# A change to a kernel

A Trainium2 kernel in raw Bass. Each change is traced through the code before it is run; then its result is given, and at the end why.

## The inputs

From the reference program:

~~~python
kernel_name = 'mk_gnn_resnorm_d2_gnn_r64_2a4d6d'
~~~

The reference program's inputs, by name, type and shape:

~~~text
x: float32 [512, 512]
src: int32 [16384]
dst: int32 [16384]
edge_attr_8: float32 [16384, 8]
edge_type_2: int32 [16384]
L0_gnn_Wq: float32 [512, 512]
L0_gnn_bq: float32 [512]
L0_gnn_Wk: float32 [512, 512]
L0_gnn_bk: float32 [512]
L0_gnn_Wv: float32 [512, 512]
L0_gnn_bv: float32 [512]
L0_gnn_Wo: float32 [512, 512]
L0_gnn_bo: float32 [512]
L0_gnn_ln1_g: float32 [512]
L0_gnn_ln1_b: float32 [512]
L0_gnn_ln2_g: float32 [512]
L0_gnn_ln2_b: float32 [512]
L0_gnn_W1: float32 [512, 1024]
L0_gnn_b1: float32 [1024]
L0_gnn_W2: float32 [1024, 512]
L0_gnn_b2: float32 [512]
L1_gnn_basis1: float32 [30, 512, 512]
L1_gnn_att1: float32 [2, 30]
L1_gnn_gate_w1: float32 [2, 512, 1]
L1_gnn_root1: float32 [512, 512]
L1_gnn_bias1: float32 [512]
L1_gnn_basis2: float32 [30, 512, 512]
L1_gnn_att2: float32 [2, 30]
L1_gnn_gate_w2: float32 [2, 512, 1]
L1_gnn_root2: float32 [512, 512]
L1_gnn_bias2: float32 [512]
~~~

## The kernel

This version passes the check below. Parts that the changes do not touch are left out, as marked.

~~~python
from contextlib import ExitStack
import concourse.bass as bass
from concourse import mybir
F32, BF16, F16 = mybir.dt.float32, mybir.dt.bfloat16, mybir.dt.float16
I32, U32 = mybir.dt.int32, mybir.dt.uint32
ALU = mybir.AluOpType
ACT = mybir.ActivationFunctionType
AX = mybir.AxisListType.X
RMAX = bass.bass_isa.ReduceOp.max
P = 128
N = 512
C = 512
# ... lines 13 to 20 stand in the diff
EC = EDGES // P
# ... lines 22 to 32 stand in the diff
RHS_W = UW * BIN
GROUPS = 4
BP = GROUPS * BASES
TILE_ROWS = 4
TILES = C // GROUPS // TILE_ROWS
RING = 4
NO_EDGE = 2.0 ** 100
# ... lines 40 to 46 stand in the diff
    return start, end - step + 1, step
def build(nc, x, src, dst, etype, attr, cols, rows, wq, wk, wv, wo, w1, w2, basis, att, gates, roots, out):
    edge_rows = nc.dram_tensor("edge_rows", (NS * P, FIELDS), F32).ap()
    w_rows = nc.dram_tensor("w_rows", (2, TYPES * GROUPS, P, C), F32).ap()
    ctx = ExitStack()
    with ctx:
        def sb(name, shape, dt=F32):
            return ctx.enter_context(nc.sbuf_tensor(name, shape, dt))
        def sem(name):
            return ctx.enter_context(nc.semaphore(name))
        dense = sb("dense", [P, NC * NM * N])
        mats = dense[:, :].rearrange("p (c a r) -> p c a r", c=NC, a=NM)
        qk = sb("qk", [P, 2 * H * N])
        q_t = qk[:, 0:H * N].rearrange("p (h n) -> p h n", h=H)
        k_t, heads_t = (qk[:, a * N:(a + NC) * N].rearrange("p (c n) -> p c n", c=NC) for a in (H, H + NC))
        v1 = sb("v1", [P, NC, H // 2, 3, D])
        x0 = sb("x0", [P, NC, C])
        ring = sb("ring", [P, RING, TILE_ROWS * C])
        wrows = sb("wrows", [P, 2, 2, C])
        pool_mem = sb("pool_mem", [P, 7200])
# ... lines 67 to 80 stand in the diff
        colv = sb("colv", [P, 4 * 6 + 8])
        bq_scaled = sb("bq_scaled", [P, NC])
        stats = sb("stats", [P, NC, 6])
        mv = sb("mv", [P, NC, 2])
        rstd = sb("rstd", [P, NC])
# ... lines 86 to 92 stand in the diff
            for s in shape:
                n *= s
            size = n * (2 if dt in (BF16, F16) else 4) // 4
            v = base[:, start:start + size]
            v = v if dt == F32 else v.bitcast(dt)
            if len(shape) == 2:
                v = v.rearrange("p (a b) -> p a b", a=shape[0])
# ... lines 100 to 111 stand in the diff
        attr_sb, at = carve(pool_mem, at, [EC, H])
# ... lines 113 to 143 stand in the diff
        none_t, none = probs, ring[:, 3, :].rearrange("p (c n) -> p c n", c=NC)
        row4 = wrows[:, :, :, :].rearrange("p a b n -> p (a b) n")
        wo_sb = ring[:, 0, :].rearrange("p (c n) -> p c n", c=NC)
        w1_sb = ring[:, 1:3, :].rearrange("p a n -> p (a n)").rearrange("p (c n) -> p c n", c=NC)
        w2_sb, root_a, w_a = mats[:, :, 0:2], mats[:, :, 2], mats[:, :, 3:5]
        w_b, root_b = mats[:, :, 5:7], mats[:, :, 7]
        z2, z2_t, x1 = q_t[:, 0:4], q_t[:, 4:8], k_t
        h1_t = exps[:, :, :, :].rearrange("p a c n -> p (a c) n")
        msgs, (junk, at) = exps, carve(pool_mem, H * N, [2, N])
# ... lines 153 to 177 stand in the diff
        score_mm, max_ready, exp_done = sem("score_mm"), sem("max_ready"), sem("exp_done")
        exp_mm, prob_done, value_mm, head_done = (sem(n) for n in (
            "exp_mm", "prob_done", "value_mm", "head_done"))
        late_in, wo_in, w1_in, w2_in = sem("late_in"), sem("wo_in"), sem("w1_in"), sem("w2_in")
        wa_in, wb_in = sem("wa_in"), sem("wb_in")
        x1_mm, gates_in = sem("x1_mm"), sem("gates_in")
        z2_ready, z2_mm, z2_ev = sem("z2_ready"), sem("z2_mm"), sem("z2_ev")
        h1_mm, h1_ev, x2_mm = sem("h1_mm"), sem("h1_ev"), sem("x2_mm")
        y_ready, y_mm, y_ev = sem("y_ready"), sem("y_mm"), sem("y_ev")
        gate_ready, gate_ev = sem("gate_ready"), sem("gate_ev")
# ... lines 188 to 198 stand in the diff
            for layer in range(2):
                rows_of = basis[layer].rearrange("b (g i) o -> (b g) (i o)", g=GROUPS)
                to = w_rows[layer].rearrange("g (m j) o -> g m j o", j=TILE_ROWS)
                def load_tiles(m):
                    for k in range(RING):
                        sp.wait_ge(basis_mm, m + (layer * TILES + k + 1))
                        sp.dma_start(ring[0:BP, k, :], rows_of[:, bass.ds((m + k) * (TILE_ROWS * C), TILE_ROWS * C)])\
                          .then_inc(basis_in[k], 16)
                def store_rows(m):
                    for half in range(2):
                        sp.wait_ge(basis_ev, m + (layer * TILES + 2 * half + 2 + EV0))
                        for j in range(TILE_ROWS):
                            sp.dma_start(to[:, bass.ds(m + 2 * half, 2), j, :],
                                         wrows[32 * j:32 * j + TYPES * GROUPS, half, :, :]).then_inc(w_out[half], 16)
# ... lines 213 to 226 left out
            for layer, (w_to, root_to, w_done) in enumerate(((w_a, root_a, wa_in), (w_b, root_b, wb_in))):
                sp.wait_ge(prob_done, (5, 8)[layer] * NC)
                for c in range(NC):
                    sp.dma_start(w_to[:, c], w_rows[layer].rearrange("(t c) p n -> p c t n", t=TYPES)[:, c]).then_inc(w_done, 16)
                sp.dma_start(root_to, roots[layer].rearrange("(c p) n -> p c n", p=P)).then_inc(w_done, 16)
            sp.wait_ge(head_done, H)
            sp.dma_start(gate_rows, gates.unsqueeze(0).to_broadcast([P, 2 * TYPES, C])).then_inc(gates_in, 16)
            for c in range(NC):
                sp.wait_ge(out_ready, c + 1)
                sp.dma_start(out[c * P:(c + 1) * P, :], g1_out[:, c, :]).then_inc(out_done, 16)
            sp.wait_ge(out_done, 16 * NC)
        @block.gpsimd
        def _(pool):
            pool.iota(iota_bin[:, :], [[1, NBIN]], base=0, channel_multiplier=0,
# ... lines 241 to 247 stand in the diff
                               pattern=[[-1, P]], channel_multiplier=1).then_inc(consts, 1)
# ... lines 249 to 271 stand in the diff
                pool.tensor_copy(stage_idx[:, half, :], edge_idx[:, bass.ds(j, 8)]).then_inc(staged, 1)
                pool.tensor_copy(stage_row[:, half, :, :], fields[:, bass.ds(j, 8), :]).then_inc(staged, 1)
                pool.wait_ge(staged, n)
                pool.sem_inc(stage_go, 1)
                for k in range(8):
                    pool.indirect_dma_start(
                        out=edge_rows, out_offset=bass.IndirectOffsetOnAxis(ap=stage_idx[:, half, k:k + 1], axis=0),
# ... lines 279 to 303 stand in the diff
            act.sem_inc(basis_ev, EV0)
            def roots_of_variance(n):
                for c in range(NC):
                    act.wait_ge(var_ready, NC * n + c + 1)
                    act.activation(rstd[:, c:c + 1], rstd[:, c:c + 1], ACT.Sqrt).then_inc(std_ready, 1)
            def basis_rows(half, n, turn):
                if turn is not None:
                    act.wait_ge(w_out[half], turn)
# ... lines 312 to 317 stand in the diff
            for c in range(NC):
                act.activation(z_t[:, c, :], ps[:, c, :], ACT.Identity, scale=colv[:, c:c + 1],
# ... lines 320 to 345 stand in the diff
            for k in range(STEPS):
                h, r = divmod(k, NC)
                act.wait_ge(max_ready, k + 1)
                if h >= 2:
                    act.wait_ge(exp_mm, NC * (h - 1))
                act.activation(exps[:, h % 2, r, :], ps[:, r, :], ACT.Exp, scale=-1.0,
                               bias=neg_max[:, h, r:r + 1]).then_inc(exp_done, 1)
            roots_of_variance(1)
            act.wait_ge(z2_mm, NC)
            for c in range(NC):
                act.activation(z2_t[:, c, :], ps[:, c, :], ACT.Identity, scale=colv[:, 16 + c:17 + c],
                               bias=colv[:, 20 + c:21 + c]).then_inc(z2_ev, 1)
# ... lines 358 to 361 left out
            for layer in range(2):
                to, done, ev = ((y_t, y_mm, y_ev), (g1_t, g1_mm, g1_ev))[layer]
# ... lines 364 to 366 left out
                act.wait_ge(gate_ready, layer + 1)
                act.activation(gate[:, :, :], gate_dot[:, :, :], ACT.Sigmoid).then_inc(gate_ev, 1)
                act.wait_ge(gate_ev, layer + 1)
                for g in range(TYPES * NC):
                    t, c = divmod(g, NC)
                    act.wait_ge(msg_mm, TYPES * NC * layer + g + 1)
                    act.activation(msgs[:, t, c, :], ps[:, 4 + c, :], ACT.Copy,
                                   scale=gate[:, c, t:t + 1]).then_inc(msg_ev, 1)
            roots_of_variance(3)
        @block.vector
        def _(dve):
            count = [0]
            def step(ins):
# ... lines 380 to 386 stand in the diff
            step(dve.tensor_tensor(onehot_bin, bin_f.unsqueeze(1).to_broadcast([P, NBIN, EC]),
                                   iota_bin[:, :].unsqueeze(2).to_broadcast([P, NBIN, EC]), ALU.is_equal))
            flat_oh = onehot_bin.rearrange("p b e -> p (b e)")
# ... lines 390 to 392 left out
            step(dve.memset(bin_base[:, 0:1], 0.0))
            step(dve.tensor_copy(bin_cum[:, 1:NBIN + 1], running[:, :, EC - 1:EC].rearrange("p b e -> p (b e)")))
            dve.tensor_tensor(bin_cnt[:, :], bin_cum[:, 1:NBIN + 1], bin_cum[:, 0:NBIN], ALU.subtract).then_inc(cnt_ready, 1)
# ... lines 396 to 422 stand in the diff
                    step(dve.reciprocal(rstd[:, c:c + 1], rstd[:, c:c + 1]))
                    dve.tensor_scalar(to[:, c, :], v[:, c, :], mv[:, c, 0:1], rstd[:, c:c + 1], ALU.subtract, ALU.mult)\
                       .then_inc(ready, 1)
                for c in range(NC):
                    arrive(c)
                    step(dve.bn_stats(stats[:, c, :], v[:, c, :]))
                    step(dve.bn_aggr(mv[:, c, :], stats[:, c, :]))
                    dve.tensor_scalar(rstd[:, c:c + 1], mv[:, c, 1:2], EPS, None, ALU.add).then_inc(var_ready, 1)
# ... lines 431 to 474 stand in the diff
            dve.sem_inc(slot_added, ADDED0)
# ... lines 476 to 490 stand in the diff
                dve.tensor_scalar(none_t[:, c, :], none_t[:, c, :], 0.0, NO_EDGE, ALU.is_equal, ALU.mult).then_inc(none_ready, 1)
            def largest(k):
                h, r = divmod(k, NC)
                dve.wait_ge(score_mm, k + 1)
                dve.tensor_tensor_reduce(out=ps[:, r, :], in0=ps[:, r, :], in1=none[:, r, :], scale=1.0, scalar=NO_EDGE,
                                         op0=ALU.add, op1=ALU.min, accum_out=neg_max[:, h, r:r + 1]).then_inc(max_ready, 1)
            def prob(k):
                h, c = divmod(k, NC)
                dve.wait_ge(exp_mm, k + 1)
                if h >= 1:
# ... lines 501 to 521 stand in the diff
                    step(dve.tensor_tensor(x0[:, k - STEPS, :], x0[:, k - STEPS, :], row4[:, 0, :], ALU.add))
            def bring_x1(c):
                dve.wait_ge(x1_mm, c + 1)
# ... lines 525 to 534 left out
            def gate_dots(layer, v, c):
                for t in range(TYPES):
                    ins = dve.tensor_tensor_reduce(out=junk[:, t, :], in0=v[:, c, :], in1=gate_rows[:, TYPES * layer + t, :],
                                                   scale=1.0, scalar=0.0, op0=ALU.mult, op1=ALU.add,
# ... lines 539 to 562 left out
        def _(pe):
            mm = nc.tensor.matmul
            def transpose_rows(v, r, bank, ready, done):
                pe.wait_ge(ready, r + 1)
                for c in range(NC):
                    last = nc.tensor.transpose(ps[:, bank + c, r * P:(r + 1) * P], v[:, r, c * P:(c + 1) * P], ident[:, :])
                last.then_inc(done, 1)
            def product(bank, pairs, done=None, start=True, stop=True):
                for i, (l, r) in enumerate(pairs):
                    last = mm(ps[:, bank, :], l, r, start=start and i == 0, stop=stop and i == len(pairs) - 1)
                if done is not None:
                    last.then_inc(done, 1)
            def then_transposes(make, v, bank, ready, done):
                for n in range(NC):
                    make(n)
                    if n >= 1:
                        transpose_rows(v, n - 1, bank, ready, done)
                transpose_rows(v, NC - 1, bank, ready, done)
            def basis_tile(layer, k, n, turn):
# ... lines 582 to 632 stand in the diff
                transpose_rows(none_t, r, 0, none_ready, none_mm)
            pe.wait_ge(basis_ev, 2 * TILES + EV0)
            def scores(k):
# ... lines 636 to 640 left out
                mm(ps[:, r, :], q_t[:, h, r * P:(r + 1) * P], k_t[:, h // 2, :], start=True, stop=True).then_inc(score_mm, 1)
            def transpose_exps(k):
# ... lines 643 to 646 left out
                for r in range(NC):
                    last = nc.tensor.transpose(ps[:, 4 + k % 2, r * P:(r + 1) * P], exps[:, h % 2, r, c * P:(c + 1) * P],
# ... lines 649 to 730 left out
~~~

## The check

Each version is built for the chip and then run in the instruction-level simulator with its race detector on. The run must end, and the outputs must be finite and agree with the reference within bounds. A version can fail by a data race, a semaphore race, a deadlock, NaN or inf, wrong values, a read of memory that it has not written, or a refusal by the build. The simulator fills memory that was never written with NaN and refuses most reads of bytes that still belong to an earlier tile.

## Change 1, to the kernel above

~~~diff
--- before.py
+++ after.py
@@ -13,8 +13,6 @@
 NC = C // P
 H = 8
 D = C // H
-SLOT_TURN = 16
-TILED = 128
 HID = 1024
 NH = HID // P
 EDGES = 16384
@@ -22,11 +20,17 @@
 TYPES = 2
 BASES = 30
 EPS = 1e-5
+QKV_BANKS = (0, 1, 2, 3, 6, 7)
 SCALE = 1.0 / 8.0
 BIN = 16
 NBIN = N // BIN
-NS = 160
-FIELDS = 12
+GROUP = 2 * P
+NS = 192
+PAIRS = NS // 2
+FIELDS = 15
+FIRST_SLOTS = 16
+FIRST = 24
+SLOT_TURN, TILED = 16, 32
 NM = H + TYPES
 UW = 3 * H + TYPES
 HI_W, LO_W = NM * BIN, H * BIN
@@ -40,7 +44,7 @@
 TINY = 1e-37
 STEPS = H * NC
 EXP_LAG, VALUE_LAG = 5, 7
-ADDED0, MM0, TILE0, EV0 = 2, 4, RING, 2
+ADDED0, MM0, TILE0, EV0 = 4, 4, RING, 2
 COLS = ["L0_gnn_ln1_g", "L0_gnn_ln1_b", "L0_gnn_bq", "L0_gnn_bk", "L0_gnn_ln2_g", "L0_gnn_ln2_b", "L0_gnn_b1"]
 ROWS = ["L0_gnn_bv", "L0_gnn_bo", "L0_gnn_b2", "L1_gnn_bias1", "L1_gnn_bias2"]
 def span(start, end, step):
@@ -67,14 +71,13 @@
         stage_idx = sb("stage_idx", [P, 2, 8], U32)
         stage_row = sb("stage_row", [P, 2, 8, FIELDS])
         ident = sb("ident", [P, P])
-        ident_b = sb("ident_b", [P, P], BF16)
         tri = sb("tri", [P, P])
         ones = sb("ones", [P, P])
-        zero_blk = sb("att_blk", [P, 2, 32])
+        att_blk = sb("att_blk", [P, 2, 32])
         iota_node = sb("iota_node", [P, N], F16)
-        iota_bin = sb("iota_bin", [P, NBIN])
-        iota_src = sb("iota_src", [P, BIN])
-        iota_slot = sb("iota_slot", [1, NS])
+        iota_bin = sb("iota_bin", [P, NBIN], F16)
+        iota_src = sb("iota_src", [P, BIN], BF16)
+        iota_pair = sb("iota_pair", [1, PAIRS])
         group_diff = sb("group_diff", [P, TYPES, GROUPS], I32)
         group_mask = sb("group_mask", [P, TYPES, GROUPS])
         att_sb = sb("att_sb", [BP, 2, TYPES])
@@ -86,7 +89,7 @@
         neg_max = sb("neg_max", [P, H, NC])
         gate_dot = sb("gate_dot", [P, NC, TYPES])
         gate = sb("gate", [P, NC, TYPES])
-        slot_off = sb("slot_off", [1, NS], I32)
+        pair_off = sb("pair_off", [1, PAIRS], I32)
         ps = ctx.enter_context(nc.psum_tensor("ps", [P, 8, 512], F32))
         def carve(base, start, shape, dt=F32):
             n = 1
@@ -100,12 +103,24 @@
             elif len(shape) == 3:
                 v = v.rearrange("p (a b c) -> p a b c", a=shape[0], b=shape[1])
             return v, start + size
-        onehot_bin, at = carve(dense, 0, [NBIN, EC])
-        running, at = carve(dense, at, [NBIN, EC])
+        onehot_bin, at = carve(dense, 0, [NBIN, EC], F16)
+        running, at = carve(dense, at, [NBIN, EC], F16)
+        places, at = carve(dense, at, [NBIN, EC])
         wqkv, at = carve(dense, at, [3, NC, C])
         z, at = carve(dense, at, [NC, C])
         z_t, at = carve(dense, at, [NC, N])
-        bv_row = dense[:, at:at + C]
+        bv_row, at = carve(dense, at, [C])
+        weight_f, at = carve(dense, at, [EC, H])
+        bin_cum, at = carve(dense, at, [NBIN + 1])
+        bin_base, at = carve(dense, at, [NBIN + 1])
+        bin_cnt, at = carve(dense, at, [NBIN])
+        bin_pairs_i, at = carve(dense, at, [NBIN], I32)
+        bin_pairs_s, at = carve(dense, at, [NBIN], I32)
+        bin_pairs, at = carve(dense, at, [NBIN])
+        bin_off, at = carve(dense, at, [NBIN])
+        bias_max, at = carve(dense, at, [H])
+        bias_top, at = carve(dense, at, [H])
+        assert at <= NC * NM * N
         src_i, at = carve(pool_mem, 0, [EC], I32)
         dst_i, at = carve(pool_mem, at, [EC], I32)
         typ_i, at = carve(pool_mem, at, [EC], I32)
@@ -113,31 +128,21 @@
         fields, at = carve(pool_mem, at, [EC, FIELDS])
         src_lo, at = carve(pool_mem, at, [EC], I32)
         src_hi, at = carve(pool_mem, at, [EC], I32)
-        bin_f, at = carve(pool_mem, at, [EC])
+        bin_f, at = carve(pool_mem, at, [EC], F16)
         pos, at = carve(pool_mem, at, [EC])
         pos_i, at = carve(pool_mem, at, [EC], I32)
         pos_lo, at = carve(pool_mem, at, [EC], I32)
         pos_hi, at = carve(pool_mem, at, [EC], I32)
         edge_idx, at = carve(pool_mem, at, [EC], U32)
-        filler = pool_mem[:, at:at + NS * FIELDS].rearrange("p (s f) -> p s f", f=FIELDS)
-        assert at + NS * FIELDS <= 7200
-        sort_mem = wrows[:, :, :, :].rearrange("p a b n -> p (a b n)")
-        bin_cum, at = sort_mem[:, 0:NBIN + 1], NBIN + 1
-        bin_base, at = sort_mem[:, at:at + NBIN + 1], at + NBIN + 1
-        bin_cnt, at = carve(sort_mem, at, [NBIN])
-        bin_slots_i, at = carve(sort_mem, at, [NBIN], I32)
-        bin_slots_s, at = carve(sort_mem, at, [NBIN], I32)
-        bin_slots, at = carve(sort_mem, at, [NBIN])
-        bin_off, at = carve(sort_mem, at, [NBIN])
-        bias_max, at = carve(sort_mem, at, [H])
-        bias_top, at = carve(sort_mem, at, [H])
+        filler, at = carve(pool_mem, at, [NS // 2, FIELDS])
+        fields_b = fields.rearrange("p e f -> p (e f)").bitcast(BF16).rearrange("p (e f) -> p e f", e=EC)
+        assert at <= 7200
         edges, at = carve(pool_mem, 0, [NS + 2, FIELDS])
-        factors, at = carve(pool_mem, at, [NS, UW], BF16)
+        edges_b = edges.rearrange("p s f -> p (s f)").bitcast(BF16).rearrange("p (s f) -> p s f", s=NS + 2)
+        targets, at = carve(pool_mem, at, [4, N], BF16)
+        rhs, at = carve(pool_mem, at, [4, RHS_W], BF16)
         in_bin, at = carve(pool_mem, at, [NS, BIN], BF16)
-        targets, at_t = carve(pool_mem, at, [4, N], BF16)
-        rhs, at_r = carve(pool_mem, at_t, [4, RHS_W], BF16)
-        weight_f, _ = carve(pool_mem, at, [NS, H])
-        assert at_r <= 7200 and at + NS * H <= 7200
+        assert at <= 7200
         exps, at = carve(pool_mem, 0, [2, NC, N])
         probs, at = carve(pool_mem, at, [NC, N])
         inv_sum, at = carve(pool_mem, at, [N])
@@ -153,25 +158,26 @@
         gate_rows, at = carve(pool_mem, at, [2 * TYPES, C])
         y, y_t, g1_out, g1_t = z2, z2_t, x1, heads_t
         assert at <= 7200
-        edges_in, attr_in, x_in, small_in = sem("edges_in"), sem("attr_in"), sem("x_in"), sem("small_in")
+        src_in, edges_in, attr_in, x_in, small_in = sem("src_in"), sem("edges_in"), sem("attr_in"), sem("x_in"), sem("small_in")
         wqkv_in = sem("wqkv_in")
         consts, bin_const = sem("consts"), sem("bin_const")
-        filled, fill_done = sem("filled"), sem("fill_done")
+        filled, fill_done, pool_done = sem("filled"), sem("fill_done"), sem("pool_done")
         dve_done = sem("dve_done")
         att_ready = sem("att_ready")
         basis_in = [sem(f"basis_in{i}") for i in range(RING)]
         basis_mm, basis_ev = sem("basis_mm"), sem("basis_ev")
         w_out = [sem(f"w_out{i}") for i in range(2)]
-        pmax_ready, top_ready = sem("pmax_ready"), sem("top_ready")
+        pmax_ready, top_ready, weight_ready = sem("pmax_ready"), sem("top_ready"), sem("weight_ready")
         bins_read, bq_ready = sem("bins_read"), sem("bq_ready")
-        cnt_ready, cnt_mm, idx_ready = sem("cnt_ready"), sem("cnt_mm"), sem("idx_ready")
+        cnt_ready, cnt_mm, idx_ready, fields_ready = sem("cnt_ready"), sem("cnt_mm"), sem("idx_ready"), sem("fields_ready")
+        src_lo_ready, dve_fields = sem("src_lo_ready"), sem("dve_fields")
         staged, stage_go = sem("staged"), sem("stage_go")
         scattered = [sem(f"scattered{i}") for i in range(2)]
         sorted_in = sem("sorted_in")
         var_ready, std_ready = sem("var_ready"), sem("std_ready")
         z_ready, z_mm, z_ev = sem("z_ready"), sem("z_mm"), sem("z_ev")
         qk_mm, qk_ev, v_mm, v_ev = sem("qk_mm"), sem("qk_ev"), sem("v_mm"), sem("v_ev")
-        w_exp, factor_ready = sem("w_exp"), sem("factor_ready")
+        in_bin_ready = sem("in_bin_ready")
         target_ready = sem("target_ready")
         rhs_ready, slot_mm, slot_added = sem("rhs_ready"), sem("slot_mm"), sem("slot_added")
         none_ready, none_mm, none_ev = sem("none_ready"), sem("none_mm"), sem("none_ev")
@@ -188,11 +194,24 @@
         msg_mm, msg_ev, agg_mm = sem("msg_mm"), sem("msg_ev"), sem("agg_mm")
         g1_ready, g1_mm, g1_ev = sem("g1_ready"), sem("g1_mm"), sem("g1_ev")
         out_ready, out_done = sem("out_ready"), sem("out_done")
-        n_consts = 11
+        n_consts, early_consts = 11, 6
+        def edge_fields(eng, e, done, base):
+            hi, types, mid, lo = (fields_b[:, e, 4 + a:4 + b] for a, b in (
+                (0, H), (H, H + TYPES), (H + TYPES, 2 * H + TYPES), (2 * H + TYPES, UW)))
+            eng.tensor_copy(fields[:, e, 0:1].rearrange("p e f -> p (e f)"), dst_i[:, e]).then_inc(done, 1)
+            eng.tensor_copy(fields[:, e, 1:2].rearrange("p e f -> p (e f)"), src_lo[:, e]).then_inc(done, 1)
+            first, second = (types[:, :, t:t + 1].rearrange("p e f -> p (e f)") for t in range(TYPES))
+            eng.tensor_scalar(first, typ_i[:, e], 0.0, None, ALU.is_equal).then_inc(done, 1)
+            eng.tensor_tensor(mid, weight_f[:, e], hi, ALU.subtract).then_inc(done, 1)
+            eng.wait_ge(done, base + 4)
+            eng.tensor_scalar(second, first, -1.0, 1.0, ALU.mult, ALU.add).then_inc(done, 1)
+            eng.tensor_tensor(weight_f[:, e], weight_f[:, e], hi, ALU.subtract).then_inc(done, 1)
+            eng.wait_ge(done, base + 6)
+            eng.tensor_tensor(lo, weight_f[:, e], mid, ALU.subtract).then_inc(fields_ready, 1)
         block = ctx.enter_context(nc.Block())
         @block.sync
         def _(sp):
-            sp.dma_start(src_i, src).then_inc(edges_in, 16)
+            sp.dma_start(src_i, src).then_inc(src_in, 16)
             sp.dma_start(attr_sb, attr).then_inc(attr_in, 16)
             sp.dma_start(dst_i, dst).then_inc(edges_in, 16)
             sp.dma_start(typ_i, etype).then_inc(edges_in, 16)
@@ -241,7 +260,9 @@
                       allow_small_or_imprecise_dtypes=True).then_inc(bin_const, 1)
             pool.memset(ones[:, :], 1.0).then_inc(consts, 1)
             pool.memset(ident[:, :], 0.0).then_inc(consts, 1)
-            pool.wait_ge(consts, 2)
+            pool.iota(group_diff[:, :, :], [[0, TYPES], [-1, GROUPS]], base=0, channel_multiplier=1).then_inc(consts, 1)
+            pool.memset(att_blk[:, :, :], 0.0).then_inc(consts, 1)
+            pool.wait_ge(consts, 4)
             pool.affine_select(out=tri[:, :], in_=ones[:, :], compare_op=ALU.is_gt, fill=0.0, base=0,
                                pattern=[[1, P]], channel_multiplier=-1).then_inc(consts, 1)
             pool.affine_select(out=ident[:, :], in_=ident[:, :], compare_op=ALU.not_equal, fill=1.0, base=0,
@@ -249,23 +270,27 @@
             pool.memset(filler, 0.0).then_inc(filled, 1)
             pool.wait_ge(filled, 1)
             pool.memset(filler[:, :, 1:2], -1.0).then_inc(filled, 1)
-            pool.memset(filler[:, :, 4:FIELDS], -80.0).then_inc(filled, 1)
-            pool.wait_ge(filled, 3)
-            pool.dma_start(edge_rows.rearrange("(p s) f -> p s f", s=NS), filler).then_inc(fill_done, 16)
+            pool.wait_ge(filled, 2)
+            for half in range(2):
+                pool.dma_start(edge_rows.rearrange("(k p s) f -> k p s f", k=2, p=P)[half], filler).then_inc(fill_done, 16)
+            pool.wait_ge(pmax_ready, 1)
+            pool.partition_all_reduce(bias_top, bias_max, P, RMAX).then_inc(pool_done, 1)
+            pool.wait_ge(pool_done, 1)
+            pool.tensor_scalar(bias_top, bias_top, -1.0, None, ALU.mult).then_inc(top_ready, 1)
+            pool.wait_ge(edges_in, 32)
+            pool.wait_ge(src_lo_ready, 1)
+            pool.wait_ge(weight_ready, H + 1)
+            edge_fields(pool, slice(0, FIRST), pool_done, 1)
             pool.iota(iota_node[:, :], [[1, N]], base=0, channel_multiplier=0,
                       allow_small_or_imprecise_dtypes=True).then_inc(consts, 1)
             pool.iota(iota_src[:, :], [[1, BIN]], base=0, channel_multiplier=0,
                       allow_small_or_imprecise_dtypes=True).then_inc(consts, 1)
-            pool.iota(iota_slot[:, :], [[1, NS]], base=0, channel_multiplier=0,
+            pool.iota(iota_pair[:, :], [[1, PAIRS]], base=0, channel_multiplier=0,
                       allow_small_or_imprecise_dtypes=True).then_inc(consts, 1)
-            pool.iota(group_diff[:, :, :], [[0, TYPES], [-1, GROUPS]], base=0, channel_multiplier=1).then_inc(consts, 1)
-            pool.memset(zero_blk[:, :, :], 0.0).then_inc(consts, 1)
             pool.memset(q_t, 0.0).then_inc(consts, 1)
             pool.memset(v1[:, :, :, 1, :], 1.0).then_inc(consts, 1)
-            pool.wait_ge(pmax_ready, 1)
-            pool.partition_all_reduce(bias_top[:, :], bias_max[:, :], P, RMAX).then_inc(top_ready, 1)
             pool.wait_ge(idx_ready, 1)
-            pool.wait_ge(fill_done, 16)
+            pool.wait_ge(fill_done, 32)
             def scatter(j, half, turn, n):
                 if turn is not None:
                     pool.wait_ge(scattered[half], turn)
@@ -279,25 +304,33 @@
                         in_=stage_row[:, half, k, :], in_offset=None).then_inc(scattered[half], 16)
             for half in range(2):
                 scatter(8 * half, half, None, 2 * half + 2)
-            with pool.Fori(*span(16, EC, 16)) as j:
+            scatter(16, 0, 8 * 16, 6)
+            pool.wait_ge(idx_ready, 2)
+            pool.wait_ge(fields_ready, 2)
+            scatter(24, 1, 8 * 16, 8)
+            with pool.Fori(*span(32, EC, 16)) as j:
                 for half in range(2):
                     scatter(j + 8 * half, half, j * 8, j // 4 + (2 * half + 2))
             for i in range(2):
                 pool.wait_ge(scattered[i], EC // 2 * 16)
             pool.dma_start(edges[:, 0:NS, :], edge_rows.rearrange("(p s) f -> p s f", s=NS)).then_inc(sorted_in, 16)
-            pool.wait_ge(factor_ready, 1)
-            with pool.Fori(*span(0, NS, 4)) as s:
+            def rhs_slots(start, end):
+              with pool.Fori(*span(start, end, 4)) as s:
                 for k in range(4):
                     pool.wait_ge(slot_mm, s + (k + 1))
+                    factors = edges_b[:, bass.ds(s + k, 1), 4:4 + UW].rearrange("p s a -> p (s a)")
                     pool.tensor_tensor(
-                        rhs[:, k, :].rearrange("p (a r) -> p a r", r=BIN),
-                        factors[:, bass.ds(s + k, 1), :].rearrange("p s a -> p (s a)").unsqueeze(2).to_broadcast([P, UW, BIN]),
+                        rhs[:, k, :].rearrange("p (a r) -> p a r", r=BIN), factors.unsqueeze(2).to_broadcast([P, UW, BIN]),
                         in_bin[:, bass.ds(s + k, 1), :].to_broadcast([P, UW, BIN]), ALU.mult).then_inc(rhs_ready, 1)
+            pool.wait_ge(in_bin_ready, 1)
+            rhs_slots(0, FIRST_SLOTS)
+            pool.wait_ge(in_bin_ready, 2)
+            rhs_slots(FIRST_SLOTS, NS)
         @block.scalar
         def _(act):
-            act.dma_start(x0[:, :, :], x.rearrange("(c p) n -> p c n", p=P)).then_inc(x_in, 16)
             act.dma_start(att_sb[:, :, :], att).then_inc(small_in, 16)
             act.dma_start(colv[:, :], cols).then_inc(small_in, 16)
+            act.dma_start(x0[:, :, :], x.rearrange("(c p) n -> p c n", p=P)).then_inc(x_in, 16)
             act.dma_start(bv_row, rows[0:1, :].to_broadcast([P, C])).then_inc(small_in, 16)
             for i, w in enumerate((wq, wk, wv)):
                 act.dma_start(wqkv[:, i], w.rearrange("(c p) n -> p c n", p=P)).then_inc(wqkv_in, 16)
@@ -312,6 +345,15 @@
                 for k in range(2):
                     act.wait_ge(basis_mm, n + (k + 1 + TILE0))
                     act.activation(wrows[:, half, k, :], ps[:, 4 + k, :], ACT.Copy).then_inc(basis_ev, 1)
+            act.wait_ge(attr_in, 16)
+            act.wait_ge(top_ready, 1)
+            for h in range(H):
+                act.activation(weight_f[:, :, h:h + 1], attr_sb[:, :, h:h + 1], ACT.Exp,
+                               bias=bias_top[:, h:h + 1]).then_inc(weight_ready, 1)
+            act.wait_ge(weight_ready, H)
+            act.activation(fields_b[:, :, 4:4 + H], weight_f, ACT.Copy).then_inc(weight_ready, 1)
+            for half in range(2):
+                basis_rows(half, 2 * half, None)
             roots_of_variance(0)
             act.wait_ge(small_in, 48)
             act.wait_ge(z_mm, NC)
@@ -320,26 +362,23 @@
                                bias=colv[:, 4 + c:5 + c]).then_inc(z_ev, 1)
             act.wait_ge(bq_ready, 1)
             act.wait_ge(consts, n_consts)
-            for g in range(2 * NC):
+            for g in range(3 * NC):
                 kind, m = divmod(g, NC)
-                act.wait_ge(qk_mm, g + 1)
+                bank = QKV_BANKS[g % len(QKV_BANKS)]
+                if kind < 2:
+                    act.wait_ge(qk_mm, g + 1)
                 if kind == 0:
                     for e in range(2):
                         own = slice(D * e, D * e + D)
-                        act.activation(q_t[own, 2 * m + e, :], ps[own, 4 + m, :], ACT.Identity, scale=-SCALE,
+                        act.activation(q_t[own, 2 * m + e, :], ps[own, bank, :], ACT.Identity, scale=-SCALE,
                                        bias=bq_scaled[own, m:m + 1]).then_inc(qk_ev, 1)
-                else:
-                    act.activation(k_t[:, m, :], ps[:, m, :], ACT.Identity, bias=colv[:, 12 + m:13 + m]).then_inc(qk_ev, 1)
-            for half in range(2):
-                basis_rows(half, 2 * half, None)
-            with act.Fori(*span(4, TILES, 4)) as m:
+                elif kind == 1:
+                    act.activation(k_t[:, m, :], ps[:, bank, :], ACT.Identity, bias=colv[:, 12 + m:13 + m]).then_inc(qk_ev, 1)
+                n = RING + 2 * g
+                basis_rows(g % 2, n, 64 * (n // RING))
+            with act.Fori(*span(TILES - RING, 2 * TILES, 4)) as m:
                 for half in range(2):
                     basis_rows(half, m + 2 * half, m * 16)
-            act.wait_ge(sorted_in, 16)
-            act.activation(weight_f, edges[:, 0:NS, 4:FIELDS], ACT.Exp).then_inc(w_exp, 1)
-            with act.Fori(*span(0, TILES, 4)) as m:
-                for half in range(2):
-                    basis_rows(half, m + (TILES + 2 * half), m * 16 + TILES * 16)
             for c in range(NC):
                 act.wait_ge(none_mm, NC)
                 act.activation(none[:, c, :], ps[:, c, :], ACT.Copy).then_inc(none_ev, 1)
@@ -380,7 +419,7 @@
                 count[0] += 1
                 ins.then_inc(dve_done, 1)
                 dve.wait_ge(dve_done, count[0])
-            dve.wait_ge(edges_in, 48)
+            dve.wait_ge(src_in, 16)
             dve.wait_ge(bin_const, 1)
             step(dve.tensor_scalar(src_hi, src_i, 4, None, ALU.logical_shift_right))
             step(dve.tensor_copy(bin_f, src_hi))
@@ -396,27 +435,25 @@
             dve.wait_ge(attr_in, 16)
             dve.tensor_reduce(bias_max[:, :], attr_sb.rearrange("p e h -> p h e"), AX, ALU.max).then_inc(pmax_ready, 1)
             dve.wait_ge(cnt_mm, 1)
-            step(dve.tensor_scalar(bin_slots_i[:, :], ps[:, 7, NBIN:2 * NBIN], float(P - 1), None, ALU.add))
-            step(dve.tensor_scalar(bin_slots_s[:, :], bin_slots_i[:, :], 7, None, ALU.logical_shift_right))
-            step(dve.tensor_copy(bin_slots[:, :], bin_slots_s[:, :]))
-            step(dve.tensor_tensor_scan(bin_base[:, 1:NBIN + 1], bin_slots[:, :], bin_slots[:, :], 0.0, ALU.add, ALU.max))
-            step(dve.scalar_tensor_tensor(bin_off[:, :], bin_base[:, 0:NBIN], float(P), ps[:, 7, 0:NBIN], ALU.mult, ALU.add))
+            step(dve.tensor_scalar(bin_pairs_i[:, :], ps[:, 7, NBIN:2 * NBIN], float(GROUP - 1), None, ALU.add))
+            step(dve.tensor_scalar(bin_pairs_s[:, :], bin_pairs_i[:, :], 8, None, ALU.logical_shift_right))
+            step(dve.tensor_copy(bin_pairs[:, :], bin_pairs_s[:, :]))
+            step(dve.tensor_tensor_scan(bin_base[:, 1:NBIN + 1], bin_pairs[:, :], bin_pairs[:, :], 0.0, ALU.add, ALU.max))
+            step(dve.scalar_tensor_tensor(bin_off[:, :], bin_base[:, 0:NBIN], float(GROUP), ps[:, 7, 0:NBIN], ALU.mult, ALU.add))
             dve.sem_inc(bins_read, 1)
             step(dve.scalar_tensor_tensor(bin_off[:, :], bin_off[:, :], -1.0, bin_cum[:, 0:NBIN], ALU.add, ALU.subtract))
-            step(dve.tensor_tensor(running, running, bin_off[:, :].unsqueeze(2).to_broadcast([P, NBIN, EC]), ALU.add))
-            step(dve.tensor_tensor(running, running, onehot_bin, ALU.mult))
-            step(dve.tensor_reduce(pos, running.rearrange("p b e -> p e b"), AX, ALU.add))
-            step(dve.tensor_copy(pos_i, pos))
-            step(dve.tensor_scalar(pos_lo, pos_i, P - 1, None, ALU.bitwise_and))
-            step(dve.tensor_scalar(pos_hi, pos_i, 7, None, ALU.logical_shift_right))
-            step(dve.scalar_tensor_tensor(edge_idx, pos_lo, float(NS), pos_hi, ALU.mult, ALU.add))
-            step(dve.tensor_scalar(src_lo, src_i, BIN - 1, None, ALU.bitwise_and))
-            for f, v in ((0, dst_i), (1, src_lo), (2, typ_i)):
-                step(dve.tensor_copy(fields[:, :, f:f + 1].rearrange("p e f -> p (e f)"), v))
-            step(dve.memset(fields[:, :, 3:4], 0.0))
-            dve.wait_ge(top_ready, 1)
-            dve.tensor_tensor(fields[:, :, 4:FIELDS], attr_sb, bias_top[:, :].unsqueeze(1).to_broadcast([P, EC, H]),
-                              ALU.subtract).then_inc(idx_ready, 1)
+            def edge_places(e, n):
+                here = places[:, :, 0:n]
+                step(dve.tensor_tensor(here, running[:, :, e], bin_off.unsqueeze(2).to_broadcast([P, NBIN, n]), ALU.add))
+                step(dve.tensor_tensor(here, here, onehot_bin[:, :, e], ALU.mult))
+                step(dve.tensor_reduce(pos[:, e], here.rearrange("p b e -> p e b"), AX, ALU.add))
+                step(dve.tensor_copy(pos_i[:, e], pos[:, e]))
+                step(dve.tensor_scalar(pos_lo[:, e], pos_i[:, e], P - 1, None, ALU.bitwise_and))
+                step(dve.tensor_scalar(pos_hi[:, e], pos_i[:, e], 7, None, ALU.logical_shift_right))
+                dve.scalar_tensor_tensor(edge_idx[:, e], pos_lo[:, e], float(NS), pos_hi[:, e],
+                                         ALU.mult, ALU.add).then_inc(idx_ready, 1)
+            dve.tensor_scalar(src_lo, src_i, BIN - 1, None, ALU.bitwise_and).then_inc(src_lo_ready, 1)
+            edge_places(slice(0, FIRST), FIRST)
             def norm(n, v, to, ready, arrive):
                 def finish(c):
                     dve.wait_ge(std_ready, NC * n + c + 1)
@@ -431,44 +468,42 @@
                     if c >= 1:
                         finish(c - 1)
                 finish(NC - 1)
-            dve.wait_ge(x_in, 16)
-            norm(0, x0, z, z_ready, lambda c: None)
-            dve.wait_ge(consts, n_consts)
+            dve.wait_ge(consts, early_consts)
             step(dve.tensor_scalar(group_diff[:, :, :], group_diff[:, :, :], GROUPS - 1, None, ALU.bitwise_and))
             step(dve.tensor_scalar(group_mask[:, :, :], group_diff[:, :, :], 0.0, None, ALU.is_equal))
             dve.wait_ge(small_in, 48)
             for layer in range(2):
                 dve.tensor_tensor(
-                    zero_blk[0:BP, layer, 0:TYPES * GROUPS].rearrange("p (t g) -> p t g", t=TYPES), group_mask[0:BP, :, :],
+                    att_blk[0:BP, layer, 0:TYPES * GROUPS].rearrange("p (t g) -> p t g", t=TYPES), group_mask[0:BP, :, :],
                     att_sb[:, layer, :].unsqueeze(2).to_broadcast([BP, TYPES, GROUPS]), ALU.mult).then_inc(att_ready, 1)
-            step(dve.tensor_copy(ident_b[:, :], ident[:, :]))
             dve.tensor_scalar(bq_scaled[:, :], colv[:, 8:12], -SCALE, None, ALU.mult).then_inc(bq_ready, 1)
-            cmp = dense[0:1, 0:NS * NBIN].rearrange("p (s b) -> p s b", b=NBIN)
-            step(dve.tensor_tensor(cmp, bin_base[0:1, 0:NBIN].unsqueeze(1).to_broadcast([1, NS, NBIN]),
-                                   iota_slot[:, :].unsqueeze(2).to_broadcast([1, NS, NBIN]), ALU.is_le))
-            slot_f = dense[0:1, NS * NBIN:NS * NBIN + NS]
-            step(dve.tensor_reduce(slot_f, cmp, AX, ALU.add))
-            step(dve.tensor_scalar(slot_off[:, :], slot_f, -1.0, float(BIN), ALU.add, ALU.mult))
+            dve.wait_ge(x_in, 16)
+            norm(0, x0, z, z_ready, lambda c: None)
+            edge_places(slice(FIRST, EC), EC - FIRST)
+            dve.wait_ge(edges_in, 32)
+            dve.wait_ge(src_lo_ready, 1)
+            dve.wait_ge(weight_ready, H + 1)
+            edge_fields(dve, slice(FIRST, EC), dve_fields, 0)
+            dve.wait_ge(consts, n_consts)
+            cmp = dense[0:1, 0:PAIRS * NBIN].rearrange("p (s b) -> p s b", b=NBIN)
+            dve.wait_ge(idx_ready, 2)
+            step(dve.tensor_tensor(cmp, bin_base[0:1, 0:NBIN].unsqueeze(1).to_broadcast([1, PAIRS, NBIN]),
+                                   iota_pair[:, :].unsqueeze(2).to_broadcast([1, PAIRS, NBIN]), ALU.is_le))
+            pair_f = dense[0:1, PAIRS * NBIN:PAIRS * NBIN + PAIRS]
+            step(dve.tensor_reduce(pair_f, cmp, AX, ALU.add))
+            step(dve.tensor_scalar(pair_off[:, :], pair_f, -1.0, float(BIN), ALU.add, ALU.mult))
             for c in range(NC):
                 dve.wait_ge(v_mm, c + 1)
-                dve.tensor_tensor(v1[:, c, :, 0:3:2, :], ps[:, 4 + c, :].rearrange("p (m e d) -> p m e d", e=2, d=D),
+                dve.tensor_tensor(v1[:, c, :, 0:3:2, :], ps[:, QKV_BANKS[(2 * NC + c) % len(QKV_BANKS)], :].rearrange("p (m e d) -> p m e d", e=2, d=D),
                                   bv_row.rearrange("p (m e d) -> p m e d", e=2, d=D), ALU.add).then_inc(v_ev, 1)
             dve.wait_ge(v_ev, NC)
             step(dve.memset(dense[:, :], 0.0))
             dve.wait_ge(sorted_in, 16)
             step(dve.memset(edges[:, NS:NS + 2, :], 0.0))
-            hi, mid, lo = (factors[:, :, a:a + H] for a in (0, H + TYPES, 2 * H + TYPES))
-            step(dve.tensor_tensor(in_bin, edges[:, 0:NS, 1:2].to_broadcast([P, NS, BIN]),
-                                   iota_src[:, :].unsqueeze(1).to_broadcast([P, NS, BIN]), ALU.is_equal))
-            step(dve.tensor_scalar(factors[:, :, H:H + 1], edges[:, 0:NS, 2:3], 0.0, None, ALU.is_equal))
-            step(dve.tensor_scalar(factors[:, :, H + 1:H + 2], edges[:, 0:NS, 2:3], 0.0, None, ALU.not_equal))
-            dve.wait_ge(w_exp, 1)
-            step(dve.tensor_copy(hi, weight_f))
-            step(dve.tensor_tensor(weight_f, weight_f, hi, ALU.subtract))
-            step(dve.tensor_copy(mid, weight_f))
-            step(dve.tensor_tensor(weight_f, weight_f, mid, ALU.subtract))
-            dve.tensor_copy(lo, weight_f).then_inc(factor_ready, 1)
-            dve.wait_ge(factor_ready, 1)
+            for start, end in ((0, FIRST_SLOTS), (FIRST_SLOTS, NS)):
+                n = end - start
+                dve.tensor_tensor(in_bin[:, start:end, :], edges[:, start:end, 1:2].to_broadcast([P, n, BIN]),
+                                  iota_src[:, :].unsqueeze(1).to_broadcast([P, n, BIN]), ALU.is_equal).then_inc(in_bin_ready, 1)
             def target(s, k):
                 dve.tensor_scalar(targets[:, k, :], iota_node[:, :], edges[:, bass.ds(s, 1), 0:1].rearrange("p s f -> p (s f)"),
                                   None, ALU.is_equal).then_inc(target_ready, 1)
@@ -476,15 +511,17 @@
             target(0, 0)
             target(1, 1)
             with dve.Fori(*span(0, NS, 8)) as s:
-                for k in range(8):
+                for k in range(0, 8, 2):
                     target(s + (k + 2), (k + 2) % 4)
-                    offset = dve.value_load(slot_off[0:1, bass.ds(s + k, 1)], min_val=0, max_val=N - BIN)
-                    dve.wait_ge(slot_mm, s + (k + 1 + MM0))
+                    target(s + (k + 3), (k + 3) % 4)
+                    offset = dve.value_load(pair_off[0:1, bass.ds(s // 2 + k // 2, 1)], min_val=0, max_val=N - BIN)
+                    dve.wait_ge(slot_mm, s + (k + 2 + MM0))
                     dve.wait_ge(slot_added, s + (k + ADDED0))
                     to = mats.rearrange("p c a r -> p (c a) r")[:, :, bass.ds(offset, BIN)]\
                         .rearrange("p (b a) r -> p b a r", b=2)
-                    got = ps[:, 2 * (k % 2):2 * (k % 2) + 2, 0:2 * HI_W].rearrange("p b (a r) -> p b a r", r=BIN)
-                    dve.tensor_tensor(to, got, to, ALU.add).then_inc(slot_added, 1)
+                    bank = k % 4
+                    got = ps[:, bank:bank + 2, 0:2 * HI_W].rearrange("p b (a r) -> p b a r", r=BIN)
+                    dve.tensor_tensor(to, got, to, ALU.add).then_inc(slot_added, 2)
             dve.wait_ge(slot_added, NS + ADDED0)
             for c in range(NC):
                 step(dve.tensor_tensor(none_t[:, c, :], mats[:, c, H, :], mats[:, c, H + 1, :], ALU.add))
@@ -501,21 +538,23 @@
                     dve.wait_ge(value_mm, k + 1 - NC)
                 dve.tensor_tensor(probs[:, c, :], ps[:, 4 + k % 2, :], mats[:, c, h, :], ALU.mult).then_inc(prob_done, 1)
             def head_out(h):
-                o, e = ps[:, 6 + h % 2, :], h % 2
-                mine, others = slice(D * e, D * e + D), slice(D * (1 - e), D * (1 - e) + D)
-                dve.wait_ge(value_mm, NC * (h + 1))
-                step(dve.tensor_scalar(inv_sum[mine], o[others], TINY, None, ALU.max))
-                step(dve.reciprocal(inv_sum[mine], inv_sum[mine]))
-                dve.tensor_tensor(heads_t[mine, h // 2, :], o[mine], inv_sum[mine], ALU.mult).then_inc(head_done, 1)
-                dve.wait_ge(head_done, h + 1)
+                halves = [(slice(D * e, D * e + D), slice(D * (1 - e), D * (1 - e) + D)) for e in range(2)]
+                for e, (mine, others) in enumerate(halves):
+                    dve.wait_ge(value_mm, NC * (h + e + 1))
+                    step(dve.tensor_scalar(inv_sum[mine], ps[others, 6 + e, :], TINY, None, ALU.max))
+                step(dve.reciprocal(inv_sum, inv_sum))
+                for e, (mine, others) in enumerate(halves):
+                    dve.tensor_tensor(heads_t[mine, h // 2, :], ps[mine, 6 + e, :], inv_sum[mine],
+                                      ALU.mult).then_inc(head_done, 1)
+                dve.wait_ge(head_done, h + 2)
             dve.wait_ge(none_ev, NC)
             for k in range(STEPS + VALUE_LAG + 1):
                 if k < STEPS:
                     largest(k)
                 if 0 <= k - EXP_LAG < STEPS:
                     prob(k - EXP_LAG)
-                if k - VALUE_LAG > 0 and (k - VALUE_LAG) % NC == 0:
-                    head_out((k - VALUE_LAG) // NC - 1)
+                if k - VALUE_LAG > 0 and (k - VALUE_LAG) % (2 * NC) == 0:
+                    head_out((k - VALUE_LAG) // NC - 2)
                 if k == STEPS:
                     dve.wait_ge(late_in, 16)
                 if STEPS <= k < STEPS + NC:
@@ -582,51 +621,65 @@
                 pe.wait_ge(basis_in[k], turn)
                 pe.wait_ge(basis_ev, n + 1)
                 for j in range(TILE_ROWS):
-                    last = mm(ps[32 * j:32 * j + 32, 4 + k % 2, :], zero_blk[0:BP, layer, :],
+                    last = mm(ps[32 * j:32 * j + 32, 4 + k % 2, :], att_blk[0:BP, layer, :],
                               ring[0:BP, k, j * C:(j + 1) * C], start=True, stop=True)
                 last.then_inc(basis_mm, 1)
             pe.sem_inc(basis_mm, TILE0)
             pe.sem_inc(slot_mm, MM0)
-            pe.wait_ge(consts, n_consts)
+            pe.wait_ge(consts, early_consts)
             pe.wait_ge(cnt_ready, 1)
             mm(ps[:, 7, 0:NBIN], tri[:, :], bin_cnt[:, :], start=True, stop=True)
             mm(ps[:, 7, NBIN:2 * NBIN], ones[:, :], bin_cnt[:, :], start=True, stop=True).then_inc(cnt_mm, 1)
+            pe.wait_ge(att_ready, 2)
+            for n in range(RING):
+                basis_tile(0, n, n, 16)
             for r in range(NC):
                 transpose_rows(z, r, 0, z_ready, z_mm)
             pe.wait_ge(wqkv_in, 48)
             pe.wait_ge(z_ev, NC)
             pe.wait_ge(bins_read, 1)
-            for g in range(2 * NC):
+            for g in range(3 * NC):
                 kind, m = divmod(g, NC)
-                product((4, 0)[kind] + m, [(wqkv[:, kind, c, m * P:(m + 1) * P], z_t[:, c, :]) for c in range(NC)], qk_mm)
-            for n in range(NC):
-                pe.wait_ge(qk_ev, 2 * (n + 1))
-                product(4 + n, [(z_t[:, c, n * P:(n + 1) * P], wqkv[:, 2, c, :]) for c in range(NC)], v_mm)
-            pe.wait_ge(v_ev, 2)
-            pe.wait_ge(att_ready, 2)
-            with pe.Fori(*span(0, TILES, RING)) as m:
+                bank = QKV_BANKS[g % len(QKV_BANKS)]
+                if g >= len(QKV_BANKS):
+                    f = g - len(QKV_BANKS)
+                    pe.wait_ge(qk_ev, 2 * (f + 1) if f < NC else NC + f + 1)
+                own = slice(m * P, (m + 1) * P)
+                if kind < 2:
+                    product(bank, [(wqkv[:, kind, c, own], z_t[:, c, :]) for c in range(NC)], qk_mm)
+                else:
+                    product(bank, [(z_t[:, c, own], wqkv[:, 2, c, :]) for c in range(NC)], v_mm)
+                for n in range(RING + 2 * g, RING + 2 * g + 2):
+                    basis_tile(0, n % RING, n, 16 * (n // RING + 1))
+            for n in range(TILES - RING, TILES):
+                basis_tile(0, n % RING, n, 16 * (n // RING + 1))
+            with pe.Fori(*span(TILES, 2 * TILES - TILED // RING, RING)) as m:
                 for k in range(RING):
-                    basis_tile(0, k, m + k, m * (16 // RING) + 16)
+                    basis_tile(1, k, m + k, m * (16 // RING) + 16)
+            pe.wait_ge(qk_ev, 3 * NC)
+            pe.wait_ge(v_ev, NC)
             def slot(s, k):
                 pe.wait_ge(target_ready, s + (k + 1))
                 pe.wait_ge(rhs_ready, s + (k + 1))
-                pe.wait_ge(slot_added, s + (k + 1))
+                if k % 2 == 0:
+                    pe.wait_ge(slot_added, s + (k + 2))
                 for c in range(NC):
-                    o = ps[:, 2 * (k % 2) + c // 2, HI_W * (c % 2):HI_W * (c % 2) + HI_W]
+                    bank = k // 2 % 2 * 2 + c // 2
+                    o = ps[:, bank, HI_W * (c % 2):HI_W * (c % 2) + HI_W]
                     t = targets[:, k % 4, c * P:(c + 1) * P]
-                    mm(o, t, rhs[:, k % 4, 0:HI_W], start=True, stop=False)
+                    mm(o, t, rhs[:, k % 4, 0:HI_W], start=k % 2 == 0, stop=False)
                     mm(o[:, 0:LO_W], t, rhs[:, k % 4, HI_W:HI_W + LO_W], start=False, stop=False)
-                    last = mm(o[:, 0:LO_W], t, rhs[:, k % 4, HI_W + LO_W:RHS_W], start=False, stop=True)
+                    last = mm(o[:, 0:LO_W], t, rhs[:, k % 4, HI_W + LO_W:RHS_W], start=False, stop=k % 2 == 1)
                 last.then_inc(slot_mm, 1)
             with pe.Fori(*span(0, TILED, SLOT_TURN)) as s:
                 for k in range(SLOT_TURN):
                     slot(s, k)
                     if k % 4 == 3:
                         t = k // 4
-                        m = s // (SLOT_TURN // RING) + t
-                        basis_tile(1, t, m + TILES, s + (TILES * 16 // RING + 16))
-            with pe.Fori(*span(TILED, NS, 4)) as s:
-                for k in range(4):
+                        first = 2 * TILES - TILED // RING
+                        basis_tile(1, t, s // (SLOT_TURN // RING) + (first + t), s + (first * 16 // RING + 16))
+            with pe.Fori(*span(TILED, NS, 8)) as s:
+                for k in range(8):
                     slot(s, k)
             pe.wait_ge(slot_added, NS + ADDED0)
             for r in range(NC):
~~~

### Trace

1. Hunks in order.
- Constants: `NS` 160 to 192, `PAIRS` 96, `FIELDS` 15, `FIRST` 24, `TILED` 32, `ADDED0` 4, `QKV_BANKS`.
- Tiles: `ident_b` goes; `att_blk`, `iota_pair`, `pair_off` are renamed or resized; `iota_bin` and `iota_src` become F16/BF16.
- Carves: sort scratch moves from `wrows` to `dense`; `factors` becomes a bf16 view of `edges`.
- Semaphores: `src_in`, `pool_done`, `weight_ready`, `fields_ready`, `src_lo_ready`, `dve_fields`, `in_bin_ready`.
- `edge_fields`: new, run on both Pool and Vector.
- Pool: constants reordered, filler in two DMAs, max negated, fields for 24 edges, scatter split, `rhs_slots`.
- Scalar: exp moves before the sort; basis rows interleave with QKV.
- Vector: `edge_places` in two parts, pairs of slots added at once, `head_out` by two heads.
- PE: QKV on six banks, basis tiles interleaved, slots paired in PSUM.

2. Do the carves fit? `dense` holds 4*10*512 = 20480 words. Sums: 2048, 4096, 8192, 14336, 16384, 18432, 18944 after `bv_row`, 19968 after `weight_f`, 20001, 20034, 20066, 20098, 20130, 20162, 20194, 20202, 20210. The limit is 20480. `pool_mem` first phase: 384, 1408, 3328, 3456, 3584, 3648, then five arrays of 128 to 4288, filler 1440 to 5728. Second phase: 2910, 3934, 4766, 6302. Both are under 7200.

3. Is the field layout right? 15 words are 30 bf16 values; columns 4:30 are hi 8, types 2, mid 8, lo 8, which is `UW` = 26. `rhs` columns 0:160, 160:288 and 288:416 match the order the PE uses.

4. Are 96 pairs enough? 16384/256 = 64 full pairs at most, plus at most one partial per bin, gives at most 96. Positions stay below 24576 = 192*128, so row indices stay in bounds.

5. Constants: `ones`, `ident`, `group_diff`, `att_blk` make 4, two selects make 6 = `early_consts`, three iotas and two memsets make 11. Counts agree.

6. Does the startup deadlock? Pool waits `pmax_ready`, sent by Vector before it waits `cnt_mm`. Scalar waits `top_ready`, then gives `weight_ready` 8 and 9. Pool then passes `weight_ready >= H + 1`. Scalar's first basis rows need PE tiles 0 to 3, which need `att_ready` 2, sent before `norm`. No cycle shows. The SP loops are left out, so their order cannot be checked.

7. QKV banks. g=6 reuses bank 0 and waits `qk_ev` 2; g=9 waits 8; g=10 (f=4) waits 9; g=11 waits 10. Vector reads V from indices (8+c)%6 = 2,3,4,5, banks 2,3,6,7, as PE writes. Bank 7's counts are released by `bins_read`. Bank 4/5 tiles wait `basis_ev` n+1, so tile n follows evacuation of n-2.

8. Basis counts. In the g loop n runs 4 to 27, then 28 to 31, then layer 1 from 32 to 55, then 56 to 63 in two slot turns. Turn at s=0: 0+56*4+16 = 240 = 16*15, right for tile 56; s=16 gives 256, right for tile 60. Scalar: n=4 waits `w_out` 64, n=26 waits 384, the loop at m=28 waits 448. All continuous.

9. Scatter counts: `staged` 2, 4, 6, 8, then j=32 gives 10; `scattered` 128 and 128, then 256. Agreed.

10. Question: who orders the Pool's own `fields` writes before the first scatter? The last write is `eng.tensor_tensor(lo, ...).then_inc(fields_ready, 1)`. Before `scatter(0, ...)` Pool waits only `idx_ready` 1 and `fill_done` 32; `pool.wait_ge(fields_ready, 2)` comes after three scatters. `tensor_copy(stage_row..., fields...)` therefore reads `lo` with no semaphore. The `pool_done` 8-bit chain covers only the earlier six writes. The Trainium skill's GPSIMD page warns for partitions of a different core; here each core reads its own partitions, with five Pool instructions and the `stage_idx` copy between. This kernel elsewhere waits even on such pairs (`filled`), so a strict detector may object. It stays open as a possible race.

11. (Correction to step 10: `pool_done` is a plain count to 7, of which six belong to `edge_fields`.)

12. Slot gating. Pair p at slot 2p waits `slot_added` 2p+2; with `ADDED0` 4 that means pairs up to p-2 are added. Banks are `k // 2 % 2 * 2 + c // 2`: pair 0 on 0,1; pair 1 on 2,3. Vector waits `slot_mm` s+k+6 = both slots of the pair plus 4, and reads `bank = k % 4` for k=0,2,4,6: 0,2,0,2. Ordered.

13. Does a pair accumulate? `mm(o, t, rhs[:, k % 4, 0:HI_W], start=k % 2 == 0, stop=False)` with `o = ps[:, bank, HI_W * (c % 2):...]`. Trace bank 0, pair 0, all 128 partitions.
- k=0, c=0: start=True, bits of bank 0 cleared, columns 0:160 written and set; mid and lo add on 0:128.
- k=0, c=1: start=True again, same bank 0, columns 160:320. The PSUM page of the Trainium skill states that `first_mm` clears the bits of the whole 2 KiB bank on the written quadrants, so bits of 0:160 are now clear; data stays. Columns 160:320 are set.
- k=1, c=0: start=False on 0:160. Bits are clear, so hi overwrites slot 0's sum instead of adding. Mid and lo then add on the new values.
- k=1, c=1: bits at 160:320 are set, so it adds correctly.
The same holds for c=2,3 in bank 1, and for banks 2,3 at k=2,3.

14. Did this exist before? There, each slot's c=0 group finished before c=1 started, and nothing returned to it, so the clear did no harm. Now the group stays open over c=1's start: the page's two-open-groups case, with no error raised on the chip.

15. How far does it go? For c=0 and c=2, every even slot's contribution to destination nodes 0:128 and 256:384 is lost. Even slots carry the first 128 edges of each occupied pair. The weights in `mats` and type counts for half the nodes are then far off; `none` marks real neighbours as absent. Values stay finite through `TINY` and `NO_EDGE`.

16. Remaining: `head_out(h)` after k-7 = 8, 16, 24, 32 gives h = 0, 2, 4, 6; `VALUE_LAG + 1` makes the last k-7 = 32. Waits `value_mm` 4(h+2) before use of both banks. `inv_sum` halves are both written before the full reciprocal. `cmp` and `pair_f` cover 0:3168 of `dense`, only `onehot_bin` and `running`, already consumed.

17. Weighing: the bank-wide clear at c=1's start is certain on every schedule and loses even slots for half the nodes. The unwaited `lo` read is only possible as a reported race, since it stays within each core's partitions. The forecast is a run that ends with finite, wrong outputs.

Verdict before the run: it gives wrong values (chance of passing: 8 in 100).

### Result

The version failed with a data race.

~~~text
RaceCondition: Single-core race (core 0)
READ(pool_mem) without proper synchronization with prior op WRITE(pool_mem) which is Pool instruction #27, but this READ is only synchronized with Pool instructions through #26.
Prior Instruction I-341 :  PL TensorTensor wait:S[pool_done]>=7 out=[dt.bfloat16@pool_mem_set+2838:[[14400, 128], [30, 24], [1, 8]]] in=[dt.float32@dense_set+18944:[[20480, 128], [1, 192]], dt.bfloat16@pool_mem_set+2830:[[14400, 128], [30, 24], [1, 8]]] op=AluOpType.subtract  update:S[fields_ready]++1
Current Instruction I-350 :  PL TensorCopy out=[dt.float32@stage_row_set:[[240, 128], [1, 120]]] in=[dt.float32@pool_mem_set+1408:[[7200, 128], [1, 120]]]  update:S[staged]++1
~~~

## Trying a fix

Step 10 found it: I-341 is the Pool's `lo` write, #27, read by I-350 after `pool_done` 7 covered #26. `fields_ready` 1 could be Vector's, so each engine needs its own count: `pool_done` 8, `dve_fields` 7. Step 13's clear by c=1 (likewise c=3) is mended too.

~~~diff
--- before.py
+++ after.py
@@ -208,5 +208,5 @@
             eng.tensor_tensor(weight_f[:, e], weight_f[:, e], hi, ALU.subtract).then_inc(done, 1)
             eng.wait_ge(done, base + 6)
-            eng.tensor_tensor(lo, weight_f[:, e], mid, ALU.subtract).then_inc(fields_ready, 1)
+            eng.tensor_tensor(lo, weight_f[:, e], mid, ALU.subtract).then_inc(done, 1)
         block = ctx.enter_context(nc.Block())
         @block.sync
@@ -290,4 +290,5 @@
             pool.memset(q_t, 0.0).then_inc(consts, 1)
             pool.memset(v1[:, :, :, 1, :], 1.0).then_inc(consts, 1)
+            pool.wait_ge(pool_done, 8)
             pool.wait_ge(idx_ready, 1)
             pool.wait_ge(fill_done, 32)
@@ -307,5 +308,5 @@
             scatter(16, 0, 8 * 16, 6)
             pool.wait_ge(idx_ready, 2)
-            pool.wait_ge(fields_ready, 2)
+            pool.wait_ge(dve_fields, 7)
             scatter(24, 1, 8 * 16, 8)
             with pool.Fori(*span(32, EC, 16)) as j:
@@ -668,5 +669,5 @@
                     o = ps[:, bank, HI_W * (c % 2):HI_W * (c % 2) + HI_W]
                     t = targets[:, k % 4, c * P:(c + 1) * P]
-                    mm(o, t, rhs[:, k % 4, 0:HI_W], start=k % 2 == 0, stop=False)
+                    mm(o, t, rhs[:, k % 4, 0:HI_W], start=k % 2 == 0 and c % 2 == 0, stop=False)
                     mm(o[:, 0:LO_W], t, rhs[:, k % 4, HI_W:HI_W + LO_W], start=False, stop=False)
                     last = mm(o[:, 0:LO_W], t, rhs[:, k % 4, HI_W + LO_W:RHS_W], start=False, stop=k % 2 == 1)
~~~

`pool_done` reaches 1 + 7 = 8 only with the Pool's `lo`, and `dve_fields` reaches 7 only with Vector's, so every staged field is ordered and neither engine's count can stand for the other's. One start per bank and pair clears both column ranges before either is written, and the odd slot then adds to both. No wait closes a cycle in the printed lines. The remaining risk is a hidden race around the moved scratch or the left-out loops. Chance of passing: 77 in 100.

The patched version stopped with an error in the simulator.

~~~text
RuntimeError: I-2212: start=False matmul into ps outside an open accumulation group in that PSUM bank (none started, already stopped, or the data belongs to another group): missing start=True?
~~~

### A second try, on top of the first

The `lo` race no longer shows, and the fault it hid in `slot` does. The first try's clear was placed for step 13, but its patch fell short. The c=0 and c=1 column groups share a bank. With one start for both, the c=0 stop at odd k comes before the c=1 matmuls with start=False, and c=1 never had a start of its own. The message allows either reading and does not say which matmul I-2212 is. A start for each c, as before, clears the bits of c=0 while its sum is open. A repair has to finish both slots for one c before the next c starts. That means working a pair at its odd k, waiting for both slots' operands, and adding 2 to `slot_mm` after the last matmul.

~~~diff
--- before.py
+++ after.py
@@ -661,16 +661,18 @@
             pe.wait_ge(v_ev, NC)
             def slot(s, k):
+                if k % 2 == 0:
+                    return
                 pe.wait_ge(target_ready, s + (k + 1))
                 pe.wait_ge(rhs_ready, s + (k + 1))
-                if k % 2 == 0:
-                    pe.wait_ge(slot_added, s + (k + 2))
+                pe.wait_ge(slot_added, s + (k + 1))
                 for c in range(NC):
                     bank = k // 2 % 2 * 2 + c // 2
                     o = ps[:, bank, HI_W * (c % 2):HI_W * (c % 2) + HI_W]
-                    t = targets[:, k % 4, c * P:(c + 1) * P]
-                    mm(o, t, rhs[:, k % 4, 0:HI_W], start=k % 2 == 0 and c % 2 == 0, stop=False)
-                    mm(o[:, 0:LO_W], t, rhs[:, k % 4, HI_W:HI_W + LO_W], start=False, stop=False)
-                    last = mm(o[:, 0:LO_W], t, rhs[:, k % 4, HI_W + LO_W:RHS_W], start=False, stop=k % 2 == 1)
-                last.then_inc(slot_mm, 1)
+                    for a in (k - 1, k):
+                        t = targets[:, a % 4, c * P:(c + 1) * P]
+                        mm(o, t, rhs[:, a % 4, 0:HI_W], start=a % 2 == 0, stop=False)
+                        mm(o[:, 0:LO_W], t, rhs[:, a % 4, HI_W:HI_W + LO_W], start=False, stop=False)
+                        last = mm(o[:, 0:LO_W], t, rhs[:, a % 4, HI_W + LO_W:RHS_W], start=False, stop=a % 2 == 1)
+                last.then_inc(slot_mm, 2)
             with pe.Fori(*span(0, TILED, SLOT_TURN)) as s:
                 for k in range(SLOT_TURN):
~~~

Each group now runs from start to stop with nothing between, and the c=1 clear meets a finished c=0 group, as in the passing kernel. Four buffers hold two pairs: Pool's slot 4 waits `slot_mm` 5 and is released at 6, and Vector issues both targets before it waits, so no cycle forms. Totals stay at NS + MM0. The risk left is a later race in moved scratch, `head_out` or a left-out loop. Chance of passing: 82 in 100.

The patched version passed the check.

The pass confirms the separate `pool_done` and `dve_fields` waits and the contiguous groups together; it was not run on a chip. The patch cures the reported race. "the fault it hid in `slot`" goes too far: I-2212 arose under the first try's `start=k % 2 == 0 and c % 2 == 0`, and the change's own starts were never run past the race. "its patch fell short" and "A repair has to finish both slots for one c before the next c starts" also go too far. On trn2 the first try's single start clears the bits of both column ranges, c=1's first matmul then overwrites its own columns, and the odd slot adds to both, so those sums are right. The second try's reordering satisfies the simulator's rule on groups and was not needed to mend the first try's sums on a chip. Given up: matmuls on an even slot before the odd slot's operands arrive, and the per-slot release of buffers.

## Why change 1 failed

The message sets the rule: queue order on Pool is not accepted as synchronization, so a wait or an explicit drain has to cover the last field write before the first read. In the earlier kernel Vector wrote all fields, and its last field write raised the `idx_ready` that Pool awaited.

The first try's run adds a rule of the simulator for matmuls like these: a start=False matmul needs an open group in its bank.

Harm on a chip from the unwaited read is unclear. Both operands start at partition 0, so each core rereads its own 16 partitions; the GPSIMD page of the Trainium skill warns of a different core.

The trace in hindsight. Step 10 found the exact pair and its missing wait, then left it "open as a possible race" on the ground that "each core reads its own partitions". Step 17 repeated that and ranked it below the PSUM fault. Step 10 allowed that "a strict detector may object", but the forecast leaned on core ownership excusing the read. The printed code argued otherwise: Pool waits on `filled` between its own memsets and on `pool_done` inside `edge_fields`, over the same partitions.

The PSUM finding in steps 13 to 15 stands by the bank-wide `first_mm` clear that the Trainium skill's PSUM page gives, though no run shows wrong values from it. The run of the first try refused that try's start=False matmul I-2212. The patched version finishes each c over both slots, so its pass does not test the original order.

Step 10's "8-bit chain" is meaningless and step 11 mends it. Step 16 is inexact: `head_out` first reads bank 6 after `value_mm` 4(h+1), and waits 4(h+2) only before it reads bank 7.

To carry over. When writes are placed on the Pool queue that also reads them, cover the last write with a wait or an explicit drain before the first read; in this check program order and shared core ownership do not count. While a PSUM sum is open, let no other start=True matmul write its bank in the same 32-partition quadrants, since that clears the bits of the sum; finishing the sum first is one way.
